# A change to a kernel

A Trainium2 kernel in raw Bass. Each change is traced through the code before it is run; then its result is given, and at the end why.

## The inputs

From the reference program:

~~~python
kernel_name = 'mk_conv_seq_d1_conv_nhwc256_r2_3cfb64'
_drawn_inputs = setup_inputs
def setup_inputs(seed: int=0):
    np.random.seed(seed)
    _w = jnp.asarray
    def _rec_inputs():
        import jax
        import jax.numpy as jnp
        _gk = jax.random.key(seed)
        x = -0.0003929 + 0.9999 * jax.random.normal(jax.random.fold_in(_gk, 1), (16, 32, 32, 128), jnp.float32)
        return x
    x = _rec_inputs()
    def _L0_conv_setup():
        import math
        import jax, jax.numpy as jnp
        import numpy as np
        B, H, W, C = (16, 32, 32, 128)
        _POS = [(-1, -1), (-1, 0), (-1, 1), (0, -1), (0, 0), (0, 1), (1, -1), (1, 0), (1, 1)]
        def _local_attn(hn, w_qkv, b_qkv):
            Bb, Hh, Ww, Cc = hn.shape
            qkv = jnp.einsum('bhwc,dc->bhwd', hn, w_qkv) + b_qkv
            q, k, v = jnp.split(qkv, 3, axis=-1)
            kp = jnp.pad(k, ((0, 0), (1, 1), (1, 1), (0, 0)))
            vp = jnp.pad(v, ((0, 0), (1, 1), (1, 1), (0, 0)))
            scale = 1.0 / math.sqrt(Cc)
            scores = jnp.stack([(q * kp[:, 1 + dy:1 + dy + Hh, 1 + dx:1 + dx + Ww, :]).sum(-1) for dy, dx in _POS], axis=-1) * scale
            w = jax.nn.softmax(scores, axis=-1)
            out = jnp.zeros_like(v)
            for i, (dy, dx) in enumerate(_POS):
                out = out + w[..., i:i + 1] * vp[:, 1 + dy:1 + dy + Hh, 1 + dx:1 + dx + Ww, :]
            return out
        key = jax.random.key(seed)
        ks = jax.random.split(key, 6)
        return {'h': jax.random.normal(ks[0], (B, H, W, C), jnp.float32), 'w_perc': jax.random.normal(ks[1], (3 * C, 1, 3, 3), jnp.float32) * 0.1, 'b_perc': jnp.zeros((3 * C,), jnp.float32), 'w_up1': jax.random.normal(ks[2], (2 * C, 3 * C, 1, 1), jnp.float32) * 0.02, 'b_up1': jnp.zeros((2 * C,), jnp.float32), 'w_up2': jax.random.normal(ks[3], (C, 2 * C, 1, 1), jnp.float32) * 0.02, 'b_up2': jnp.zeros((C,), jnp.float32), 'w_qkv': jax.random.normal(ks[4], (3 * C, C), jnp.float32) * 0.02, 'b_qkv': jnp.zeros((3 * C,), jnp.float32)}
    _L0_conv_all = _L0_conv_setup()
    _L0_conv_in = {k: v for k, v in _L0_conv_all.items() if k in ('w_perc', 'b_perc', 'w_up1', 'b_up1', 'w_up2', 'b_up2', 'w_qkv', 'b_qkv')}
    del _L0_conv_all
    return {'x': x, 'L0_conv_w_perc': _L0_conv_in['w_perc'], 'L0_conv_b_perc': _L0_conv_in['b_perc'], 'L0_conv_w_up1': _L0_conv_in['w_up1'], 'L0_conv_b_up1': _L0_conv_in['b_up1'], 'L0_conv_w_up2': _L0_conv_in['w_up2'], 'L0_conv_b_up2': _L0_conv_in['b_up2'], 'L0_conv_w_qkv': _L0_conv_in['w_qkv'], 'L0_conv_b_qkv': _L0_conv_in['b_qkv']}
def setup_inputs(seed=0):
    import zlib
    import numpy as np
    out = dict(_drawn_inputs(seed))
    spreads = {'L0_conv_b_perc': (0.0, 0.8),
     'L0_conv_b_up1': (0.0, 0.524),
     'L0_conv_b_up2': (0.0, 0.1),
     'L0_conv_b_qkv': (0.0, 0.1)}
    factors = {'L0_conv_w_perc': 3.011, 'L0_conv_w_up1': 2.804}
    for name, (base, spread) in spreads.items():
        noise = np.random.default_rng([zlib.crc32(name.encode()), seed]).standard_normal(out[name].shape)
        drawn = base * np.exp(spread * noise) if base else spread * noise
        out[name] = jnp.asarray(drawn.astype(out[name].dtype))
    for name, factor in factors.items():
        out[name] = (out[name] * factor).astype(out[name].dtype)
    return out
~~~

## The kernel

This version passes the check below. Parts that the changes do not touch are left out, as marked.

~~~python
from contextlib import ExitStack
import numpy as np
import concourse.bass as bass
from concourse import mybir
from concourse.alu_op_type import AluOpType as ALU
ACT = mybir.ActivationFunctionType
AX = mybir.AxisListType
F32 = mybir.dt.float32
F32R = mybir.dt.float32r
BF16 = mybir.dt.bfloat16
P = 128
B, H, W, C = 16, 32, 32, 128
PIX = H * W
TR = P // W
T = H // TR
CH = 512
NCH = PIX // CH
HID = 2 * C
# ... lines 19 to 23 left out
VT = C + 1
# ... lines 25 to 27 left out
WIN = W // K4
S = H * WIN
NJ = 6
ROWW = WIN + 2
PLANE = H * ROWW
M_PLACE = {1: (0, 0), 3: (0, S), 2: (1, 0), 4: (1, S), 0: (2, 0), 5: (2, S)}
M_ORDER = (1, 3, 2, 4, 0, 5)
T_PLACE = {j: i for i, j in enumerate(M_ORDER)}
# ... lines 36 to 59 left out
def build(nc, x_planes, x_rows, w_perc, b_perc, w1_c, b_up1, w2_c, b_up2, wqk_c, wv_c, b_qkv, ident_bf_c,
          mask_c, zero_c, out):
    with ExitStack() as ctx:
        def sb(name, shape, dt=F32):
            return ctx.enter_context(nc.sbuf_tensor(name, shape, dt))
        def sem(name):
            return ctx.enter_context(nc.semaphore(name))
        def psum(name, banks):
            return ctx.enter_context(nc.psum_tensor(name, [P, banks, CH], F32))
        m_ps = psum("m_ps", 3)
        s_ps = psum("s_ps", 2)
        work = psum("work", 3)
# ... lines 72 to 74 left out
        bp = sb("bp", [P, 3])
        b1 = sb("b1", [P, 2])
        b2 = sb("b2", [P, 1])
        bqk = sb("bqk", [P, 2])
        bv = sb("bv", [P, C])
        w1T = sb("w1T", [P, 3, HID])
        w2T = sb("w2T", [P, 2 * C])
        wqk_in = sb("wqk_in", [P, 2, C])
        wv_in = sb("wv_in", [P, C])
        wvT = sb("wvT", [P, VT])
        wqk = sb("wqk", [P, C])
# ... lines 86 to 89 left out
        b1eff = sb("b1eff", [P, 2])
        bq_s = sb("bq_s", [P, 1])
        wg = sb("wg", [P, 3, 3, 3])
        primer = sb("primer", [P, 1])
        whi = sb("whi", [P, NJ, 3, HID], F32R)
        wlo = sb("wlo", [P, NJ, 3, HID], F32R)
# ... lines 96 to 101 left out
        thi = sb("thi", [P, 2, NJ, S], F32R)
        tlo = sb("tlo", [P, 2, NJ, S], F32R)
        m13 = sb("m13", [P, CH])
        ps_sb = sb("ps_sb", [P, CH])
        ru_sb = sb("ru_sb", [P, CH])
# ... lines 107 to 110 left out
        w2hi = sb("w2hi", [P, 2 * C], F32R)
        w2lo = sb("w2lo", [P, 2 * C], F32R)
        h_hi = sb("h_hi", [P, PIX], F32R)
        h_lo = sb("h_lo", [P, PIX], F32R)
        wqk_hi = sb("wqk_hi", [P, C], F32R)
        wqk_lo = sb("wqk_lo", [P, C], F32R)
        h_around = sb("h_around", [P, 2, W + PIX + W])
# ... lines 118 to 142 left out
        acc = [m_ps[:, :, 0:HID], by_row(work_flat[:, 0:3 * HID]), by_row(s_flat[:, 0:3 * HID])]
# ... lines 144 to 151 left out
        biases_in = sem("biases_in")
# ... lines 153 to 156 left out
        zeroed = sem("zeroed")
        wt_ready = sem("wt_ready")
        wt_copied = sem("wt_copied")
        b1_ready = sem("b1_ready")
        b1_done = sem("b1_done")
        z_base_done = sem("z_base_done")
        filters_done = sem("filters_done")
        diag_done = sem("diag_done")
# ... lines 165 to 170 stand in the diff
        whi_done = sem("whi_done")
        wlo_done = sem("wlo_done")
        wlo_dve_done = sem("wlo_dve_done")
        primed = sem("primed")
        bq_wide_done = sem("bq_wide_done")
        consts_done = sem("consts_done")
        m_ready = sem("m_ready")
# ... lines 178 to 182 left out
        thi_done = sem("thi_done")
        m13_done = sem("m13_done")
# ... lines 185 to 190 left out
        ps_done = sem("ps_done")
        ru_done = sem("ru_done")
        y_part_done = sem("y_part_done")
        y_done = sem("y_done")
        h_done = sem("h_done")
        v_done = sem("v_done")
# ... lines 197 to 205 left out
        tlo_done = sem("tlo_done")
# ... lines 207 to 209 left out
        w2hi_done = sem("w2hi_done")
        wa_hi_done = sem("wa_hi_done")
        wa_lo_done = sem("wa_lo_done")
        w2lo_done = sem("w2lo_done")
# ... lines 214 to 219 left out
        def p_blocks(row, tiles=range(T)):
            for dk in range(3):
                shift, near = divmod(row + dk - 1, TR)
                first, end = max(tiles[0], -shift), min(tiles[-1] + 1, T - shift)
# ... lines 224 to 243 left out
        def v_bank(n, part):
            if is_last(n):
                return (m_ps[:, 2, :], work[:, 1, :], m_ps[:, 0, :])[part]
            return work[:, (1, 2, 0)[part], :]
        def o_bank(n, g):
            if isinstance(n, int) and n >= B:
                return ((work[:, 2, :], work[:, 0, :]), (m_ps[:, 1, :], m_ps[:, 2, :]),
                        (work[:, 1, :], m_ps[:, 0, :]))[n - B][g]
# ... lines 252 to 257 stand in the diff
        @block.sync
        def _(sp):
            def load(dst, src, **kw):
                sp.dma_start(dst, src, **kw).then_inc(weights_in, 16)
            def load_planes(n, par):
                sp.dma_start(xp[:, par, :, :, :].rearrange("p k r w -> p (k r w)"), x_planes[n]).then_inc(
                    x_loaded[par], 16)
            def load_rows(n, par):
                sp.dma_start(xr[:, par, :], x_rows[n]).then_inc(xr_loaded[par], 16)
            sp.dma_start(w1T[:, :, :].rearrange("p m d -> p (m d)"), w1_c).then_inc(first_in, 16)
            load_planes(0, 0)
            load(w2T[:, :], w2_c)
            load(wqk_in[:, :, :].rearrange("p j c -> p (j c)"), wqk_c)
# ... lines 271 to 276 stand in the diff
            load_rows(0, 0)
            load_rows(1, 1)
            def store_out(n):
                for g in range(2):
                    sp.wait_ge(o_done, n * 2 - 5 + g)
                    sp.dma_start(out[n - 3][:, g * CH:(g + 1) * CH],
                                 o_sb[:, g * CH:(g + 1) * CH]).then_inc(stored[g], 16)
            def store_late():
                for i, (n, g) in enumerate(LATE):
                    sp.wait_ge(o_done, (B - 3) * 2 + i + 1)
# ... lines 287 to 292 left out
            def body(n, par, conv, attn, store, more):
# ... lines 294 to 297 left out
                if attn and (not isinstance(n, int) or n + 1 < B):
                    sp.wait_ge(h_done, n * 2)
                    load_rows(n + 1, 1 - par)
                if store and from_image(n, 3):
                    store_out(n)
            steady(sp, body, store_late)
            for g in range(2):
                sp.wait_ge(stored[g], 16 * (B + g))
        @block.tensor
        def _(pe):
# ... lines 308 to 317 stand in the diff
                for dy in range(3):
                    pe.wait_ge(diag_done, 3 * dy + 3)
                    for m in range(3):
                        last = pe.matmul(acc[1][:, dy, :], diag[:, m, dy, :], w1T[:, m, :], start=(m == 0),
                                         stop=(m == 2))
                last.then_inc(tap1_done, 1)
            def small_weights():
                pe.wait_ge(weights_in, 16 * N_W)
                wq, wk = wqk_in[:, 0, :], wqk_in[:, 1, :]
                pe.matmul(work[:, 2, P:2 * P], wq, wk, start=True, stop=True)
                pe.matmul(work[:, 2, 2 * P:2 * P + 1], wq, bqk[:, 1:2], start=True, stop=True)
                pe.matmul(work[:, 2, 2 * P + 1:2 * P + 2], wk, bqk[:, 0:1], start=True, stop=True)
                pe.wait_ge(biases_in, 48)
                for g in range(2):
                    for m in range(3):
                        last = pe.matmul(work[:, 2, g:g + 1], w1T[:, m, g * P:(g + 1) * P], bp[:, m:m + 1],
# ... lines 334 to 342 stand in the diff
                b, col = M_PLACE[j]
# ... lines 344 to 365 stand in the diff
                pe.wait_ge(hhi_done, n * 2 - 1)
                pe.wait_ge(hlo_done, n * 2 - 1)
                if from_image(n, 2):
                    pe.wait_ge(z_done, n * 4 - 4)
                for c in range(NCH):
                    add(c, w2hi, 0, hid_hi, start=True, stop=False)
                    add(c, w2lo, 0, hid_hi, start=False, stop=False)
                    add(c, w2hi, 0, hid_lo, start=False, stop=False)
                pe.wait_ge(hhi_done, n * 2)
                for c in range(NCH):
                    add(c, w2hi, 1, hid_hi, start=False, stop=False)
                    add(c, w2lo, 1, hid_hi, start=False, stop=False)
                pe.wait_ge(hlo_done, n * 2)
                for c in range(NCH):
                    add(c, w2hi, 1, hid_lo, start=False, stop=True).then_inc(up_ready, 1)
            def project_q(n, hp, c, b):
                cols = slice(W + c * CH, W + (c + 1) * CH)
                pe.matmul(work[:, b, :], wqk[:, :], h_of(n - 1, hp)[:, cols], start=True, stop=True).then_inc(q_ready, 1)
# ... lines 384 to 394 left out
            def project_v(n, hp, part):
                for u, i in enumerate(V_PARTS[part]):
                    last = pe.matmul(v_bank(n, part)[:, u * VT:(u + 1) * VT], h_of(n - 1, hp)[:, W + i * P:W + (i + 1) * P], wvT[:, :],
                                     start=True, stop=True)
                last.then_inc(v_ready, 1)
            def score(n, hp, g):
                s = s_bank(g)[:, :, 0:NEAR]
                for u in range(4):
                    for row in range(TR):
                        q = ((4 * g + u) * TR + row) * W
                        last = pe.matmul(s[row * W:(row + 1) * W, u, :], q_sb[:, q:q + W],
                                         h_of(n - 1, hp)[:, q:q + NEAR], start=True, stop=True,
                                         skip_group_check=True)
                last.then_inc(s_ready, 1)
            def values(n, hp, g):
# ... lines 410 to 416 left out
                for i, first, end in blocks:
                    above = i * TR - 1
                    last = pe.matmul(o_bank(n, g)[:, (first - g * half) * W:(end - g * half) * W], v_of(n - 3, hp)[:, i, :],
# ... lines 420 to 422 left out
            def last_attention():
# ... lines 424 to 458 left out
                pe.wait_ge(v_done, n * 3)
                pe.wait_ge(z_done, n * 4)
                pe.wait_ge(rmax_done, n * 8 - 4)
                for g, fillers in enumerate((5, 3)):
                    for _ in range(fillers):
                        pe.matmul(s_ps[:, 0, 0:S], whi[:, M_ORDER[0], 0, 0:P], thi[:, 0, 0, :], start=True, stop=True)
                    pe.wait_ge(pt_done, (n - 2) * PLACED + 12 + 6 * g)
                    pe.wait_ge(pt_dve_done, 12 + 6 * g)
                    values(n + 2, 1, g)
            def body(n, par, conv, attn, store, more):
                def units(*which):
# ... lines 470 to 484 stand in the diff
                    pe.wait_ge(wa_lo_done, 1)
                    pe.wait_ge(zeroed, 5)
# ... lines 487 to 499 stand in the diff
                    pe.wait_ge(h_done, n * 2)
                    for part in range(3):
                        project_v(n, 1 - par, part)
# ... lines 503 to 528 stand in the diff
                if isinstance(n, int) and n == 0:
                    act.wait_ge(b1_done, 1)
                if from_image(n, 1):
                    act.wait_ge(hlo_done, n * 2 + (half - 1))
                nc.scalar.activation(hid[:, half, :].rearrange("p (r k s) -> p k r s", k=K4, s=WIN),
                                     y[:, half, :, :].rearrange("p k (r s) -> p k r s", s=WIN), ACT.Gelu,
                                     bias=b1eff[:, half:half + 1]).then_inc(hid_done, 1)
            def high_hid(n, half):
                act.wait_ge(hid_done, n * 2 + (half + 1))
                if from_image(n, 1):
                    act.wait_ge(up_ready, n * 2)
                nc.scalar.copy(hid_hi[:, half, :], hid[:, half, :]).then_inc(hhi_done, 1)
            def first_products(i):
                for dy in range(3):
                    nc.scalar.activation(acc[i][:, dy, :], w1T[:, 0, :], ACT.Copy,
                                         scale=wg[:, 0, dy, i:i + 1]).then_inc(first_done, 1)
            def prime_gelu():
                nc.scalar.activation(primer[:, :], w1T[:, 0, 0:1], ACT.Gelu).then_inc(primed, 1)
# ... lines 547 to 554 stand in the diff
            act.wait_ge(ident_in, 16)
            for dy in range(3):
                for m in range(3):
                    nc.scalar.activation(diag[:, m, dy, :], ident_bf[:, :], ACT.Copy,
                                         scale=wg[:, m, dy, 1:2]).then_inc(diag_done, 1)
            act.wait_ge(acc_done, 6)
# ... lines 561 to 581 stand in the diff
            def place_p(n, par, rows):
                if isinstance(n, int) and n == 2:
                    act.wait_ge(zeroed, 5)
                act.wait_ge(ptc_done, n * 2 - 2)
                if from_image(n, 4):
                    act.wait_ge(o_ready, n * 2 - 6)
                for row in rows:
                    place(par, row)
            def exp(n, i):
                act.wait_ge(rmax_done, n * 8 + (i - 7))
                nc.scalar.activation(p_sb[:, i, 0:KEYS], p_sb[:, i, 0:KEYS], ACT.Exp, bias=negmax[:, i:i + 1],
                                     scale=-1.0, accum_out=p_sum[:, i:i + 1]).then_inc(p_done, 1)
            def high_h(n, hp, c):
                act.wait_ge(h_done, n * 2 + (c - 1))
                if from_image(n, 2):
                    act.wait_ge(q_ready, n * 2 - 2)
                nc.scalar.copy(h_hi[:, c * CH:(c + 1) * CH],
                               h_of(n - 1, hp)[:, W + c * CH:W + (c + 1) * CH]).then_inc(h_hi_done, 1)
            def take_q(n, c):
                act.wait_ge(q_ready, n * 2 + (c - 1))
                sums = work[:, 0 if c == 0 else 2, :] if is_last(n) else s_ps[:, c, :]
                nc.scalar.activation(q_sb[:, c * CH:(c + 1) * CH], sums,
                                     ACT.Identity, bias=bq_s[:, :]).then_inc(q_done, 1)
# ... lines 605 to 614 left out
            def last():
# ... lines 616 to 622 left out
                for i in range(T):
                    exp(n, i)
                for g in range(2):
                    act.wait_ge(ptc_done, n * 2 + (g - 1))
                    if g == 0:
                        act.wait_ge(o_ready, n * 2 - 4)
# ... lines 629 to 634 stand in the diff
                    take_m13(n, 0)
# ... lines 636 to 644 stand in the diff
                    for c in range(NCH):
# ... lines 646 to 653 stand in the diff
                if conv:
                    take_m13(n, 1)
# ... lines 656 to 665 stand in the diff
            steady(act, body, last)
        @block.vector
        def _(dve):
            dve.wait_ge(filters_in, 16)
# ... lines 670 to 674 left out
            def transform_ab(n, par):
                d1, d2, d3, d4 = (xp[:, par, k, :, 1:WIN + 1] for k in range(K4))
                dve.wait_ge(x_loaded[par], n * 8 + (8 if par else 16))
                if from_image(n, 1):
                    dve.wait_ge(tlo_done, n * 2)
                nc.vector.scalar_tensor_tensor(out=rows(ab[:, 0, :]), in0=d2, scalar=-4.0, in1=d4, op0=ALU.mult,
                                               op1=ALU.add).then_inc(ab_done, 1)
                nc.vector.scalar_tensor_tensor(out=rows(ab[:, 1, :]), in0=d1, scalar=-4.0, in1=d3, op0=ALU.mult,
                                               op1=ALU.add).then_inc(ab_done, 1)
            def transform(n, par):
                dve.wait_ge(fcge_done, n * 3 + 3)
                f, c, g, e = fc[:, 0, :], fc[:, 1, :], ge[:, 0, :], ge[:, 1, :]
                for j, a, by, b in ((3, f, 2.0, c), (4, f, -2.0, c), (0, g, 4.0, c), (5, f, -4.0, e)):
                    nc.vector.scalar_tensor_tensor(out=t[:, T_PLACE[j], :], in0=a, scalar=by, in1=b, op0=ALU.mult,
                                                   op1=ALU.add).then_inc(td_done, 1)
            def low_t(n, par):
                for i, part in enumerate(T_PARTS):
                    dve.wait_ge(thi_done, n * 2 + (i + 1))
                    nc.vector.tensor_tensor(tlo[:, par, part, :], t[:, part, :], thi[:, par, part, :].bitcast(F32),
                                            ALU.subtract).then_inc(tlo_done, 1)
            def low_h(n, hp):
                for c in range(NCH):
                    cols = slice(c * CH, (c + 1) * CH)
                    dve.wait_ge(h_hi_done, n * 2 + (c - 1))
                    if from_image(n, 2):
                        dve.wait_ge(q_ready, n * 2 - 2)
                    nc.vector.tensor_tensor(h_lo[:, cols], h_of(n - 1, hp)[:, W + c * CH:W + (c + 1) * CH],
                                            h_hi[:, cols].bitcast(F32), ALU.subtract).then_inc(h_lo_done, 1)
            def low_weights(j, k):
                dve.wait_ge(whi_done, k)
                nc.vector.tensor_tensor(wlo[:, j, :, :], weff[j], whi[:, j, :, :].bitcast(F32),
                                        ALU.subtract).then_inc(wlo_dve_done, 1)
            def low_end(j, tap, by, k):
                dve.wait_ge(whi_done, k)
                nc.vector.scalar_tensor_tensor(out=wlo[:, j, :, :], in0=tap, scalar=by,
                                               in1=whi[:, j, :, :].bitcast(F32), op0=ALU.mult,
                                               op1=ALU.subtract).then_inc(wlo_dve_done, 1)
            for k, i in enumerate(TAPS):
                for m in (1, 2):
                    for dy in range(3):
# ... lines 715 to 719 left out
                        nc.vector.scalar_tensor_tensor(out=to[:, dy, :], in0=w1T[:, m, :],
                                                       scalar=wg[:, m, dy, i:i + 1], in1=acc[i][:, dy, :],
                                                       op0=ALU.mult, op1=ALU.add).then_inc(acc_done, 1)
# ... lines 723 to 727 left out
            dve.wait_ge(acc_done, 12)
            nc.vector.tensor_tensor(sum02, tap0, acc[2], ALU.add).then_inc(sums_done, 1)
            dve.wait_ge(tap1_done, 1)
            dve.wait_ge(sums_done, 1)
            nc.vector.tensor_tensor(weff[1], sum02, acc[1], ALU.add).then_inc(weff_done, 1)
# ... lines 733 to 768 stand in the diff
                    dve.wait_ge(hid_done, n * 2 + (half - 1))
                p, s, r, u = ps_sb[:, 0:S], ps_sb[:, S:CH], ru_sb[:, 0:S], ru_sb[:, S:CH]
                dve.wait_ge(ps_done, n * 2 + i)
                nc.vector.tensor_tensor(y[:, half, 0, :], p, s, ALU.add).then_inc(y_part_done, 1)
                nc.vector.scalar_tensor_tensor(out=y[:, half, 2, :], in0=s, scalar=4.0, in1=p, op0=ALU.mult,
                                               op1=ALU.add).then_inc(y_part_done, 1)
                dve.wait_ge(ru_done, n * 2 + i)
                nc.vector.scalar_tensor_tensor(out=y[:, half, 3, :], in0=u, scalar=8.0, in1=r, op0=ALU.mult,
                                               op1=ALU.add).then_inc(y_part_done, 1)
# ... lines 778 to 787 stand in the diff
                first, end = tiles[0], tiles[-1] + 1
                sums = v_bank(n, part)[:, 0:len(tiles) * VT].rearrange("p (t c) -> p t c", c=VT)
                dve.wait_ge(v_ready, n * 3 + (part - 2))
                nc.vector.tensor_tensor(v_of(n - 1, hp)[:, first:end, :], sums[:, :, 0:C],
                                        bv[:, :].unsqueeze(1).to_broadcast([P, len(tiles), C]),
                                        ALU.add).then_inc(v_done, 1)
            def add_zero_keys(n, g):
# ... lines 795 to 805 left out
            def row_max(n, hp, g, part):
                dve.wait_ge(z_done, n * 4 + (2 * g - 2))
                if part is not None:
                    take_v(n, hp, part)
                for u in range(4):
                    i = 4 * g + u
                    nc.vector.tensor_tensor_reduce(out=p_sb[:, i, 0:KEYS], in0=s_bank(g)[:, u, 0:KEYS],
                                                   in1=mask_bf[:, g + u, :], scale=-1.0, scalar=-NEG, op0=ALU.add,
                                                   op1=ALU.min, accum_out=negmax[:, i:i + 1]).then_inc(rmax_done, 1)
            def sums(n, g):
                tiles = slice(4 * g, 4 * g + 4)
                dve.wait_ge(p_done, n * 8 + (4 * g - 4))
                nc.vector.reciprocal(rsum[:, tiles], p_sum[:, tiles]).then_inc(rsum_done, 1)
            def turn_p(n, g):
# ... lines 820 to 838 left out
            def finish_last_y():
                dve.wait_ge(m_ready, B * 6)
                dve.wait_ge(y_part_done, B * 8 - 1)
                sums = m_ps[:, 2, :].rearrange("p (k s) -> p k s", k=2)
                for c in range(NCH):
                    rows = slice(c * S // 2, (c + 1) * S // 2)
                    y03 = y[:, 1, 0:4:3, rows]
                    nc.vector.tensor_tensor(y03, y03, sums[:, :, rows], ALU.add).then_inc(y_done, 1)
            def last():
# ... lines 848 to 882 left out
            def add_last_h():
                n, hp = B + 2, 1
                dve.wait_ge(o_ready, n * 2 - 4)
                for a in range(2):
                    cols = slice(CH + a * CH // 2, CH + (a + 1) * CH // 2)
                    nc.vector.tensor_tensor(o_of(n - 3)[:, cols], o_bank(n, 1)[:, a * CH // 2:(a + 1) * CH // 2],
                                            h_of(n - 3, hp)[:, W + cols.start:W + cols.stop],
                                            ALU.add).then_inc(o_done, 1)
            def sum_h(n, par, parts=range(NCH)):
# ... lines 892 to 894 left out
                for c in parts:
                    cols = slice(c * CH, (c + 1) * CH)
                    dve.wait_ge(up_ready, n * 2 + (c - 1))
                    nc.vector.scalar_tensor_tensor(out=h_of(n - 1, 1 - par)[:, W + c * CH:W + (c + 1) * CH],
# ... lines 899 to 919 stand in the diff
                if attn:
                    low_h(n, 1 - par)
# ... lines 922 to 931 stand in the diff
                if before_last(n):
                    combine_y(n, 1)
                    finish_last_y()
                    sums(n, 1)
                    for g in range(2):
                        turn_p(n, g)
# ... lines 938 to 949 left out
        def _(pool):
# ... lines 951 to 955 left out
            def differences(n, par):
# ... lines 957 to 968 left out
            def sums_ab(n):
                pool.wait_ge(ab_done, n * 2 + 2)
                nc.gpsimd.tensor_tensor(t[:, T_PLACE[1], :], ab[:, 0, :], ab[:, 1, :], ALU.add).then_inc(tp_done, 1)
                nc.gpsimd.tensor_tensor(t[:, T_PLACE[2], :], ab[:, 0, :], ab[:, 1, :],
                                        ALU.subtract).then_inc(tp_done, 1)
            def low_t(n, par, i):
                part = T_PARTS[i]
                pool.wait_ge(thi_done, n * 2 + (i + 1))
                nc.gpsimd.tensor_tensor(tlo[:, par, part, :], t[:, part, :], thi[:, par, part, :].bitcast(F32),
                                        ALU.subtract).then_inc(tlo_done, 1)
            def low_hid(n, half):
                pool.wait_ge(hhi_done, n * 2 + (half + 1))
                if from_image(n, 1):
                    pool.wait_ge(up_ready, n * 2)
                nc.gpsimd.tensor_tensor(hid_lo[:, half, :], hid[:, half, :], hid_hi[:, half, :].bitcast(F32),
                                        ALU.subtract).then_inc(hlo_done, 1)
# ... lines 985 to 990 left out
            differences(0, 0)
            sums_ab(0)
            for i in range(len(T_PARTS)):
                low_t(0, 0, i)
            pool.wait_ge(whi_done, 1)
            pool.wait_ge(end0_done, 1)
# ... lines 997 to 1013 stand in the diff
                        normalise(n, c)
            def last():
                for g in range(2):
                    normalise(B, g)
            steady(pool, body, last)
# ... lines 1019 to 1052 left out
~~~

## The check

Each version is built for the chip and then run in the instruction-level simulator with its race detector on. The run must end, and the outputs must be finite and agree with the reference within bounds. A version can fail by a data race, a semaphore race, a deadlock, NaN or inf, wrong values, a read of memory that it has not written, or a refusal by the build. The simulator fills memory that was never written with NaN and refuses most reads of bytes that still belong to an earlier tile. The race detector takes semaphore waits and drains, with what follows from them, as order. Queue order serves between TensorE's matmuls and transposes, except in the row-tile case below; on another engine it does not order a compute instruction's write after an earlier compute instruction's read, whatever the distance. It also counts as data races, when nothing orders them, two engines on one PSUM bank and 32-partition quadrant, reads included; two matmuls from different row tiles of one tiling mode into one bank and quadrant; and two Pool instructions in which different Q7 cores both read or both write the same 16 partitions, the cores being counted from each operand's start partition. A wait on an engine's compute instruction covers its earlier compute instructions. Most reads of SBUF or PSUM bytes last written under another tensor's name are refused, padding included.

## Change 1, to the kernel above

~~~diff
--- before.py
+++ after.py
@@ -165,6 +165,7 @@
         tap1_done = sem("tap1_done")
         first_done = sem("first_done")
         acc_done = sem("acc_done")
+        warm_done = sem("warm_done")
         sums_done = sem("sums_done")
         weff_done = sem("weff_done")
         end0_done = sem("end0_done")
@@ -252,6 +253,15 @@
             return s_ps[:, g, :]
         def s_bank(g):
             return s_ps[:, g, :].rearrange("p (t k) -> p t k", k=STEP)
+        def is_image(n, i):
+            return isinstance(n, int) and n == i
+        def m_bank(n, half, b):
+            if is_image(n, 0):
+                return ((m_ps[:, 0, :], m_ps[:, 1, :], s_ps[:, 0, :]),
+                        (work[:, 2, :], m_ps[:, 2, :], s_ps[:, 1, :]))[half][b]
+            return m_ps[:, b, :]
+        def m_count(n, half, b):
+            return 2 * b + half + 1 if is_image(n, 0) else n * 6 + (3 * half + b + 1)
         def from_image(n, base):
             return not isinstance(n, int) or n >= base
         block = ctx.enter_context(nc.Block())
@@ -271,6 +281,10 @@
             load(wv_in[:, :], wv_c)
             load(bqk[:, :], b_qkv[0:2 * C].rearrange("(j p) -> p j", p=P), allow_slow_non_contiguous=True)
             load(bv[:, :], b_qkv[2 * C:3 * C].partition_broadcast(P))
+            sp.dma_start(bp[:, :], b_perc.rearrange("(c m) -> c m", m=3)).then_inc(biases_in, 16)
+            sp.dma_start(b1[:, :], b_up1.rearrange("(h p) -> p h", p=P),
+                         allow_slow_non_contiguous=True).then_inc(biases_in, 16)
+            sp.dma_start(b2[:, :], b_up2.rearrange("(p a) -> p a", a=1)).then_inc(biases_in, 16)
             load(mask_bf[:, :, :], mask_c)
             load(zeros[:, :, :], zero_c)
             load_planes(1, 1)
@@ -308,10 +322,6 @@
             def keep_busy(count):
                 for _ in range(count):
                     pe.matmul(work[:, 2, HID + 8:CH], w1T[:, 0, 0:P], w1T[:, 0, 8:HID], start=True, stop=True)
-            def between_units(count):
-                for _ in range(count):
-                    pe.matmul(m_ps[:, 0, S:CH], whi[:, M_ORDER[0], 0, 0:P], thi[:, 0, 0, :], start=True, stop=True,
-                              skip_group_check=True)
             def middle_tap():
                 pe.wait_ge(first_in, 16)
                 keep_busy(5)
@@ -334,9 +344,22 @@
                                          start=(m == 0), stop=(m == 2))
                 last.then_inc(b1_ready, 1)
                 pe.wait_ge(bq_wide_done, 1)
-                keep_busy(5)
                 pe.matmul(work[:, 2, 2 * P + 2:2 * P + 3], bq_wide[:, :], bqk[:, 1:2], start=True,
                           stop=True).then_inc(wt_ready, 1)
+                for _ in range(4):
+                    last = pe.matmul(m_ps[:, 2, S:CH], w1T[:, 0, 0:P], w1T[:, 0, 0:S], start=True, stop=True)
+                last.then_inc(warm_done, 1)
+            def products(n, par, half, j):
+                b, col = M_PLACE[j]
+                bank = m_bank(n, half, b)
+                steps = [(dy, a, c) for dy in (1, 0, 2) for a, c in ((whi, thi), (whi, tlo), (wlo, thi))]
+                for s, (dy, a, c) in enumerate(steps):
+                    first, end = max(0, (1 - dy) * WIN), min(S, S + (1 - dy) * WIN)
+                    by = (dy - 1) * WIN
+                    last = pe.matmul(bank[:, col + first:col + end], a[:, j, dy, half * P:(half + 1) * P],
+                                     c[:, par, T_PLACE[j], first + by:end + by], start=(s == 0),
+                                     stop=(s == len(steps) - 1), skip_group_check=True)
+                return last
             def unit(n, par, i):
                 half, i = divmod(i, NJ)
                 j = M_ORDER[i]
@@ -344,22 +367,37 @@
                 if half == 0 and i in (0, 4):
                     pe.wait_ge(thi_done, n * 2 + (1 if i == 0 else 2))
                     pe.wait_ge(tlo_done, n * 2 + (1 if i == 0 else 2))
-                if col == 0 and (half == 1 or from_image(n, 1)):
+                if col == 0 and half == 0 and is_image(n, 1):
+                    pe.wait_ge((m13_done, ru_done, ru_done)[b], (1, 1, 2)[b])
+                elif col == 0:
                     pe.wait_ge((m13_done, ru_done, y_done)[b], n * 2 + half)
-                if isinstance(n, int) and n == 0 and half == 0:
-                    if j == 0:
-                        pe.wait_ge(wlo_done, 1)
-                    else:
-                        pe.wait_ge(wlo_dve_done, {1: 1, 3: 2, 2: 3, 4: 4, 5: 5}[j])
-                steps = [(dy, a, c) for dy in (1, 0, 2) for a, c in ((whi, thi), (whi, tlo), (wlo, thi))]
-                for s, (dy, a, c) in enumerate(steps):
-                    first, end = max(0, (1 - dy) * WIN), min(S, S + (1 - dy) * WIN)
-                    by = (dy - 1) * WIN
-                    last = pe.matmul(m_ps[:, b, col + first:col + end], a[:, j, dy, half * P:(half + 1) * P],
-                                     c[:, par, T_PLACE[j], first + by:end + by], start=(s == 0),
-                                     stop=(s == len(steps) - 1), skip_group_check=True)
+                last = products(n, par, half, j)
                 if col:
                     last.then_inc(m_ready, 1)
+            def first_image():
+                pe.wait_ge(thi_done, 1)
+                pe.wait_ge(tlo_done, 1)
+                pe.wait_ge(wlo_dve_done, 1)
+                products(0, 0, 0, 1)
+                pe.wait_ge(thi_done, 2)
+                pe.wait_ge(tlo_done, 2)
+                pe.wait_ge(wlo_dve_done, 2)
+                products(0, 0, 0, 5)
+                pe.wait_ge(consts_done, 2)
+                pe.wait_ge(wt_copied, 3)
+                pe.wait_ge(wa_hi_done, 1)
+                pe.wait_ge(b1_done, 1)
+                products(0, 0, 1, 1)
+                products(0, 0, 1, 5)
+                for j, k in ((3, 3), (2, 4), (4, 5)):
+                    pe.wait_ge(wlo_dve_done, k)
+                    for half in range(2):
+                        last = products(0, 0, half, j)
+                        if j != 2:
+                            last.then_inc(m_ready, 1)
+                pe.wait_ge(wlo_done, 1)
+                for half in range(2):
+                    products(0, 0, half, 0).then_inc(m_ready, 1)
             def up(n):
                 def add(c, w, half, h, **kw):
                     return pe.matmul(up_bank(n, c), w[:, half * C:(half + 1) * C], h[:, half, c * CH:(c + 1) * CH], **kw)
@@ -470,15 +508,13 @@
                     if conv:
                         for i in which:
                             unit(n, par, i)
-                if isinstance(n, int) and n == 0:
+                if is_image(n, 0):
                     middle_tap()
                     small_weights()
-                    units(0)
-                    between_units(12)
-                    units(1, 4, 2, 3)
-                else:
-                    units(0, 1, 2, 3)
-                if isinstance(n, int) and n == 1:
+                    first_image()
+                    return
+                units(0, 1, 2, 3)
+                if is_image(n, 1):
                     pe.wait_ge(wt_copied, 3)
                     pe.wait_ge(w2hi_done, 1)
                     pe.wait_ge(w2lo_done, 1)
@@ -487,13 +523,15 @@
                 if attn and from_image(n, 3):
                     for g in range(2):
                         values(n, 1 - par, g)
-                if isinstance(n, int) and n == 0:
-                    units(5)
+                units(4, 5)
+                if is_image(n, 1):
+                    units(6, 7, 8)
+                    up(n)
+                    units(9, 10, 11)
                 else:
-                    units(4, 5)
-                if attn:
-                    up(n)
-                units(6, 7, 8)
+                    if attn:
+                        up(n)
+                    units(6, 7, 8)
                 if attn:
                     for c in range(NCH):
                         project_q_parts(n, c)
@@ -503,26 +541,23 @@
                     for g in range(2):
                         pe.wait_ge(q_done, n * 2 + (g - 1))
                         score(n, 1 - par, g)
-                units(9, 10, 11)
+                if not is_image(n, 1):
+                    units(9, 10, 11)
             steady(pe, body, last_attention)
         @block.scalar
         def _(act):
             act.dma_start(wp[:, :, :, :], w_perc.rearrange("(c m) a y x -> c m (a y) x", m=3)).then_inc(filters_in, 16)
             act.dma_start(ident_bf[:, :], ident_bf_c).then_inc(ident_in, 16)
-            act.dma_start(bp[:, :], b_perc.rearrange("(c m) -> c m", m=3)).then_inc(biases_in, 16)
-            act.dma_start(b1[:, :], b_up1.rearrange("(h p) -> p h", p=P),
-                          allow_slow_non_contiguous=True).then_inc(biases_in, 16)
-            act.dma_start(b2[:, :], b_up2.rearrange("(p a) -> p a", a=1)).then_inc(biases_in, 16)
             def high_t(n, par):
                 act.wait_ge(td_done, n * 4 + 4)
                 act.wait_ge(tp_done, n * 2 + 2)
                 for part in T_PARTS:
                     nc.scalar.copy(thi[:, par, part, :], t[:, part, :]).then_inc(thi_done, 1)
             def take_m13(n, half):
-                act.wait_ge(m_ready, n * 6 + (3 * half + 1))
+                act.wait_ge(m_ready, m_count(n, half, 0))
                 if half or from_image(n, 1):
                     act.wait_ge(ru_done, n * 2 + half)
-                nc.scalar.copy(m13[:, :], m_ps[:, 0, :]).then_inc(m13_done, 1)
+                nc.scalar.copy(m13[:, :], m_bank(n, half, 0)).then_inc(m13_done, 1)
             def gelu(n, half):
                 act.wait_ge(y_part_done, n * 8 + (4 * half + 4))
                 act.wait_ge(y_done, n * 2 + (half + 1))
@@ -547,8 +582,9 @@
             def prime_exp():
                 act.wait_ge(primed, B + 1)
                 nc.scalar.activation(primer[:, :], w1T[:, 0, 0:1], ACT.Exp).then_inc(primed, 1)
+            act.wait_ge(zeroed, 1)
+            nc.scalar.activation(primer[:, :], h_around[:, 0, 0:1], ACT.Gelu).then_inc(primed, 1)
             act.wait_ge(first_in, 16)
-            prime_gelu()
             act.wait_ge(filters_done, 1)
             for i in TAPS:
                 first_products(i)
@@ -561,21 +597,24 @@
             nc.scalar.mul(whi[:, 0, :, :], tap0, -1.5).then_inc(whi_done, 1)
             nc.scalar.mul(end0, tap0, -1.5).then_inc(end0_done, 1)
             high_t(0, 0)
-            for i, j in enumerate((1, 3, 2, 4)):
-                act.wait_ge(weff_done, i + 1)
+            def high_weights(k, j):
+                act.wait_ge(weff_done, k)
                 nc.scalar.copy(whi[:, j, :, :], weff[j]).then_inc(whi_done, 1)
-                if j == 3:
-                    nc.scalar.mul(whi[:, 5, :, :], acc[2], -6.0).then_inc(whi_done, 1)
+            high_weights(1, 1)
+            act.wait_ge(acc_done, 12)
+            nc.scalar.mul(whi[:, 5, :, :], acc[2], -6.0).then_inc(whi_done, 1)
             act.wait_ge(wt_ready, 1)
             act.wait_ge(b1_ready, 1)
             wa = work[:, 2, :]
-            nc.scalar.copy(wvT[:, 0:C], wv_in[:, :]).then_inc(wt_copied, 1)
-            nc.scalar.copy(w2hi[:, :], w2T[:, :]).then_inc(w2hi_done, 1)
             nc.scalar.mul(wqk[:, :], wa[:, C:2 * C], SCALE).then_inc(wt_copied, 1)
             nc.scalar.mul(wvT[:, C:VT], wa[:, 2 * C:2 * C + 1], -SCALE).then_inc(wt_copied, 1)
             nc.scalar.mul(wqk_hi[:, :], wa[:, C:2 * C], SCALE).then_inc(wa_hi_done, 1)
             nc.scalar.mul(bq_s[:, :], wa[:, 2 * C + 1:2 * C + 2], SCALE).then_inc(consts_done, 1)
             nc.scalar.mul(bqk_s[:, :], wa[:, 2 * C + 2:2 * C + 3], -SCALE).then_inc(consts_done, 1)
+            nc.scalar.copy(wvT[:, 0:C], wv_in[:, :]).then_inc(wt_copied, 1)
+            for k, j in ((2, 3), (3, 2), (4, 4)):
+                high_weights(k, j)
+            nc.scalar.copy(w2hi[:, :], w2T[:, :]).then_inc(w2hi_done, 1)
             def place(hp, row, tiles=range(T)):
                 for rows, there, cols, to_rows, to_there, to_cols in p_blocks(row, tiles):
                     nc.scalar.copy(pt[to_rows, hp, to_there, to_cols], ptc[rows, there, cols]).then_inc(pt_done, 1)
@@ -629,6 +668,48 @@
                     for row in (0, 1):
                         place(1, row, range(4 * g, 4 * g + 4))
             def body(n, par, conv, attn, store, more):
+                if is_image(n, 0):
+                    take_m13(0, 0)
+                    high_t(1, 1)
+                    take_m13(0, 1)
+                    gelu(0, 0)
+                    high_hid(0, 0)
+                    prime_gelu()
+                    return
+                if is_image(n, 1):
+                    take_m13(1, 0)
+                    gelu(0, 1)
+                    high_hid(0, 1)
+                    take_m13(1, 1)
+                    for c in range(NCH):
+                        high_h(1, 0, c)
+                    for c in range(NCH):
+                        take_q(1, c)
+                    high_t(2, 0)
+                    gelu(1, 0)
+                    high_hid(1, 0)
+                    gelu(1, 1)
+                    for i in range(T):
+                        exp(1, i)
+                    prime_gelu()
+                    return
+                if is_image(n, 2):
+                    high_hid(1, 1)
+                    take_m13(2, 0)
+                    place_p(2, 0, (0, 1, 2))
+                    for c in range(NCH):
+                        high_h(2, 1, c)
+                    place_p(2, 0, (3,))
+                    for c in range(NCH):
+                        take_q(2, c)
+                    high_t(3, 1)
+                    gelu(2, 0)
+                    take_m13(2, 1)
+                    high_hid(2, 0)
+                    for i in range(T):
+                        exp(2, i)
+                    prime_gelu()
+                    return
                 if attn:
                     gelu(n - 1, 1)
                 if conv:
@@ -636,9 +717,7 @@
                 if attn:
                     high_hid(n - 1, 1)
                 if store:
-                    place_p(n, par, (0, 1))
-                if store:
-                    place_p(n, par, (2, 3))
+                    place_p(n, par, (0, 1, 2, 3))
                 if more:
                     high_t(n + 1, 1 - par)
                 if attn:
@@ -646,8 +725,6 @@
                         high_h(n, 1 - par, c)
                 if conv:
                     gelu(n, 0)
-                if isinstance(n, int) and n == 1:
-                    act.wait_ge(consts_done, 2)
                 if attn:
                     for c in range(NCH):
                         take_q(n, c)
@@ -656,10 +733,7 @@
                 if more:
                     high_hid(n, 0)
                 if attn:
-                    for i in range(4):
-                        exp(n, i)
-                if attn:
-                    for i in range(4, T):
+                    for i in range(T):
                         exp(n, i)
                 if conv:
                     prime_gelu()
@@ -733,36 +807,34 @@
             nc.vector.scalar_tensor_tensor(out=mix02, in0=tap0, scalar=0.25, in1=acc[2], op0=ALU.mult,
                                            op1=ALU.add).then_inc(sums_done, 1)
             low_weights(1, 2)
+            low_end(5, acc[2], -6.0, 3)
+            dve.wait_ge(biases_in, 48)
+            dve.wait_ge(consts_done, 2)
+            dve.wait_ge(wt_copied, 2)
+            dve.wait_ge(wa_hi_done, 1)
+            nc.vector.tensor_tensor(b1eff[:, :], work[:, 2, 0:2], b1[:, :], ALU.add).then_inc(b1_done, 1)
             dve.wait_ge(sums_done, 2)
+            dve.wait_ge(warm_done, 1)
             nc.vector.scalar_tensor_tensor(out=weff[3], in0=acc[1], scalar=-0.5, in1=mix02, op0=ALU.mult,
                                            op1=ALU.subtract).then_inc(weff_done, 1)
             nc.vector.tensor_tensor(weff[2], sum02, acc[1], ALU.subtract).then_inc(weff_done, 1)
-            low_weights(3, 3)
             dve.wait_ge(weff_done, 3)
             nc.vector.scalar_tensor_tensor(out=weff[4], in0=acc[1], scalar=0.5, in1=mix02, op0=ALU.mult,
                                            op1=ALU.subtract).then_inc(weff_done, 1)
+            low_weights(3, 4)
             low_weights(2, 5)
             low_weights(4, 6)
-            low_end(5, acc[2], -6.0, 4)
-            dve.wait_ge(biases_in, 48)
-            dve.wait_ge(w2hi_done, 1)
-            nc.vector.tensor_tensor(w2lo[:, :], w2T[:, :], w2hi[:, :].bitcast(F32), ALU.subtract).then_inc(w2lo_done, 1)
-            dve.wait_ge(consts_done, 2)
-            dve.wait_ge(wt_copied, 3)
-            dve.wait_ge(wa_hi_done, 1)
-            nc.vector.tensor_tensor(wqk_lo[:, :], wqk[:, :], wqk_hi[:, :].bitcast(F32), ALU.subtract).then_inc(wa_lo_done, 1)
-            nc.vector.tensor_tensor(b1eff[:, :], work[:, 2, 0:2], b1[:, :], ALU.add).then_inc(b1_done, 1)
             nc.vector.tensor_scalar(z_base[:, :, :], zeros[:, :, :], bqk_s[:, 0:1], None,
                                     ALU.add).then_inc(z_base_done, 1)
             dve.wait_ge(z_base_done, 1)
             def combine(n, half):
                 i = half + 1
                 dve.wait_ge(m13_done, n * 2 + i)
-                dve.wait_ge(m_ready, n * 6 + (3 * half + 2))
+                dve.wait_ge(m_ready, m_count(n, half, 1))
                 if half or from_image(n, 1):
                     dve.wait_ge(y_part_done, n * 8 + 4 * half)
-                nc.vector.tensor_tensor(ps_sb[:, :], m13[:, :], m_ps[:, 1, :], ALU.add).then_inc(ps_done, 1)
-                nc.vector.tensor_tensor(ru_sb[:, :], m13[:, :], m_ps[:, 1, :], ALU.subtract).then_inc(ru_done, 1)
+                nc.vector.tensor_tensor(ps_sb[:, :], m13[:, :], m_bank(n, half, 1), ALU.add).then_inc(ps_done, 1)
+                nc.vector.tensor_tensor(ru_sb[:, :], m13[:, :], m_bank(n, half, 1), ALU.subtract).then_inc(ru_done, 1)
             def combine_y(n, half):
                 i = half + 1
                 if from_image(n, 1):
@@ -778,10 +850,10 @@
                 nc.vector.scalar_tensor_tensor(out=y[:, half, 1, :], in0=u, scalar=2.0, in1=r, op0=ALU.mult,
                                                op1=ALU.add).then_inc(y_part_done, 1)
             def finish_y(n, half):
-                dve.wait_ge(m_ready, n * 6 + (3 * half + 3))
+                dve.wait_ge(m_ready, m_count(n, half, 2))
                 dve.wait_ge(y_part_done, n * 8 + (4 * half + 3))
                 y03 = y[:, half, 0:4:3, :]
-                nc.vector.tensor_tensor(y03, y03, m_ps[:, 2, :].rearrange("p (k s) -> p k s", k=2),
+                nc.vector.tensor_tensor(y03, y03, m_bank(n, half, 2).rearrange("p (k s) -> p k s", k=2),
                                         ALU.add).then_inc(y_done, 1)
             def take_v(n, hp, part):
                 tiles = V_PARTS[part]
@@ -899,21 +971,70 @@
                                                    in0=up_bank(n, c), scalar=b2[:, 0:1],
                                                    in1=xr[:, 1 - par, cols], op0=ALU.add,
                                                    op1=ALU.add).then_inc(h_done, 1)
+            def softmax_front(n, par):
+                take_v(n, 1 - par, 0)
+                for g in range(2):
+                    add_zero_keys(n, g)
+                    row_max(n, 1 - par, g, g + 1)
             def body(n, par, conv, attn, store, more):
+                if is_image(n, 0):
+                    transform_ab(1, 1)
+                    transform(1, 1)
+                    combine(0, 0)
+                    low_t(1, 1)
+                    combine_y(0, 0)
+                    finish_y(0, 0)
+                    combine(0, 1)
+                    combine_y(0, 1)
+                    finish_y(0, 1)
+                    return
+                if is_image(n, 1):
+                    combine(1, 0)
+                    combine_y(1, 0)
+                    transform_ab(2, 0)
+                    finish_y(1, 0)
+                    sum_h(1, 1)
+                    low_h(1, 0)
+                    transform(2, 0)
+                    combine(1, 1)
+                    low_t(2, 0)
+                    combine_y(1, 1)
+                    finish_y(1, 1)
+                    softmax_front(1, 1)
+                    for g in range(2):
+                        sums(1, g)
+                        turn_p(1, g)
+                    return
+                if is_image(n, 2):
+                    transform_ab(3, 1)
+                    combine(2, 0)
+                    sum_h(2, 0)
+                    low_h(2, 1)
+                    transform(3, 1)
+                    combine_y(2, 0)
+                    finish_y(2, 0)
+                    low_t(3, 1)
+                    softmax_front(2, 0)
+                    combine(2, 1)
+                    sums(2, 0)
+                    combine_y(2, 1)
+                    finish_y(2, 1)
+                    turn_p(2, 0)
+                    sums(2, 1)
+                    turn_p(2, 1)
+                    return
                 if more:
                     transform_ab(n + 1, 1 - par)
                 if conv:
                     combine(n, 0)
-                if attn and from_image(n, 3):
+                if attn:
                     for g in range(2):
                         add_h(n, 1 - par, g)
                 if more:
                     transform(n + 1, 1 - par)
-                if not from_image(n, 3) and attn:
-                    sum_h(n, par)
                 if conv:
                     combine_y(n, 0)
-                if from_image(n, 3) and attn:
+                if attn:
                     sum_h(n, par)
                 if conv:
                     finish_y(n, 0)
@@ -922,10 +1043,7 @@
                 if more:
                     low_t(n + 1, 1 - par)
                 if attn:
-                    take_v(n, 1 - par, 0)
-                    for g in range(2):
-                        add_zero_keys(n, g)
-                        row_max(n, 1 - par, g, g + 1)
+                    softmax_front(n, par)
                     sums(n, 0)
                 if conv:
                     combine(n, 1)
@@ -997,17 +1115,31 @@
             nc.gpsimd.tensor_tensor(wlo[:, 0, :, :], end0, whi[:, 0, :, :].bitcast(F32),
                                     ALU.subtract).then_inc(wlo_done, 1)
             differences(1, 1)
+            pool.wait_ge(w2hi_done, 1)
+            nc.gpsimd.tensor_tensor(w2lo[:, :], w2T[:, :], w2hi[:, :].bitcast(F32), ALU.subtract).then_inc(w2lo_done, 1)
+            pool.wait_ge(wt_copied, 1)
+            pool.wait_ge(wa_hi_done, 1)
+            nc.gpsimd.tensor_tensor(wqk_lo[:, :], wqk[:, :], wqk_hi[:, :].bitcast(F32),
+                                    ALU.subtract).then_inc(wa_lo_done, 1)
             def body(n, par, conv, attn, store, more):
-                if more:
-                    sums_ab(n + 1)
-                if attn:
-                    low_hid(n - 1, 1)
+                if is_image(n, 0):
+                    sums_ab(1)
+                    differences(2, 0)
+                    pool.wait_ge(y_part_done, 8)
+                    low_hid(0, 0)
+                    return
+                if is_image(n, 1):
+                    low_hid(0, 1)
+                    sums_ab(2)
+                else:
+                    if more:
+                        sums_ab(n + 1)
+                    if attn:
+                        low_hid(n - 1, 1)
                 if conv and (not isinstance(n, int) or n + 2 < B):
                     pool.wait_ge(tlo_done, n * 2 + 4)
                     differences(n + 2, par)
                 if more:
-                    if not from_image(n, 1):
-                        pool.wait_ge(y_done, n * 2 + 2)
                     low_hid(n, 0)
                 for c in range(NCH):
                     if attn:
~~~

### Trace

1. Hunks, in order.
- Semaphore `warm_done` is added.
- `is_image`, `m_bank` and `m_count` are added. Image 0 uses m_ps 0, m_ps 1, s_ps 0 for half 0 and work 2, m_ps 2, s_ps 1 for half 1.
- The loads of `bp`, `b1`, `b2` move from the ACT queue to SP (`biases_in`).
- PE: `between_units` and one `keep_busy(5)` go; four warm matmuls into m_ps 2 columns S:CH, `products`, `first_image` and new waits for image 1 arrive; image 1 runs units 6-8 before `up`.
- ACT: the primer reads `h_around`, the weight order changes, and bodies 0, 1, 2 are written out. The `consts_done` wait before `take_q` goes.
- DVE: `low_end(5)` and `b1eff` move early, `w2lo` and `wqk_lo` leave, and bodies 0-2 are written out.
- Pool: takes `w2lo` and `wqk_lo`; body 0 runs `differences(2, 0)` without the `tlo_done` wait.

2. Weight order. ACT raises `whi_done` for j = 0, 1, 5, 3, 2, 4. DVE uses `low_weights(1, 2)`, `low_end(5, acc[2], -6.0, 3)`, then (3, 4), (2, 5), (4, 6); these match. `weff` is written in order 1, 3, 2, 4 and `high_weights` waits 1, 2, 3, 4 for that order. `wlo_dve_done` is thus 1 to 5 for j = 1, 5, 3, 2, 4, as `first_image` waits. `wlo_done` covers j = 0. Closed.

3. Image 0 counts. `m_ready` rises after j=3 half 0 (1), half 1 (2), j=4 (3, 4), j=0 (5, 6). `m_count` gives 2b+half+1: bank 0 waits 1, 2; bank 1 waits 3, 4; bank 2 waits 5, 6. Each group's nine matmuls end before the next opens, and the first has dy=1, covering all S columns, so a `start` that clears the bank's bits spoils no open sum. Closed.

4. Do image 0's banks still hold other data? m_ps 0 is written after `wlo_dve_done` 1, behind DVE's tap sums. s_ps 0 and 1 hold `acc[2]`; its last readers are ACT's `whi[:, 5]` and DVE's `low_end`, both behind `wlo_dve_done` 2, which PE waits for. work 2 is read by ACT constants and by `b1eff`; PE waits `consts_done` 2, `wt_copied` 3, `wa_hi_done` 1 and `b1_done` 1. `acc[1]` occupies 768 columns, work 0 and half of work 1, so work 2 is clear of it. `b1eff` itself waits `consts_done` 2, so ACT and DVE do not meet in work 2. Closed.

5. Warm matmuls in m_ps 2. `acc[0]` has its dy=2 row there. ACT's first products precede `diag_done` 9, on which PE waited. What orders DVE's sums over `acc[0]` before them? The candidate is `pe.wait_ge(bq_wide_done, 1)`; its producer is left out, and DVE has left-out lines just after the tap loop's instruction. `tap0` and `sum02` must be SBUF, since the Trainium skill's PSUM page allows VectorE one PSUM tensor input and each is added to an `acc`. On the other side `dve.wait_ge(warm_done, 1)` stands before the write of `weff[3]`, so later reuse is ordered. One side remains open on unseen lines.

6. `weff[4]` now precedes `low_weights(3, 4)`. Could it overwrite `weff[3]`? In the old order the read came first with no wait for it before the write, which the detector would have flagged; they are separate. `weff_done` 3 orders it after the reads made for `weff[2]`. Closed.

7. Image 1 bank waits. Bank 0: `m13_done` 1 is the read of m_ps 0. Bank 1: `ru_done` 1 is `combine(0, 0)` reading m_ps 1. Bank 2: m_ps 2 was half 1's bank 1, read by `combine(0, 1)`, so `ru_done` 2 is right. For half 1 the counts are 3, 3, 3, met by `take_m13(1, 0)`, `combine(1, 0)`, `finish_y(1, 0)`. Closed.

8. `up(1)` and later writers of s_ps and work. Before it, units 6-8 waited `m13_done` 3 and `ru_done` 3. The first covers `take_m13(0, 1)` from work 2. The second is a DVE instruction after `finish_y(0, 0)` and `finish_y(0, 1)`, so both s_ps reads are covered whichever bank `up_bank` names. That closes it.

9. Deadlock, body 0. ACT's `take_m13(0, 0)` needs `m_ready` 1; PE needs DVE's preamble, which needs ACT constants behind `wt_ready` and `b1_ready`; those PE raises before its waits in `first_image`. Warm depends on none of the DVE lines that wait for it. Pool's `w2hi_done` wait follows `differences(1, 1)`, so transform 1 is not held. `high_t(1, 1)` needs `td_done` 8 and `tp_done` 4, both available. No cycle.

10. Deadlock, body 1. DVE `combine(1, 0)` needs `m13_done` 3 and `m_ready` 8, from units 0-3. `sum_h` needs `up_ready` 2; `up` needs `hhi_done` 2 and `hlo_done` 2, from ACT and Pool's early `low_hid(0, 1)`. `take_m13(1, 1)` needs `m_ready` 10 from unit 7, before `up`. `combine(1, 1)` needs `m_ready` 11 from unit 9, right after `up`. `low_t(2, 0)` needs `high_t(2, 0)`, after `take_q`, which needs only h products already made. No cycle.

11. Body 2. `place_p` waits `ptc_done` 2, from body 1's `turn_p`. `sum_h(2, 0)` needs `up_ready` 4; `hhi_done` 4 comes from `high_hid(1, 1)`, first on ACT, and `hlo_done` 4 follows on Pool. Unit 8 needs `ru_done` 5 and `combine(2, 0)` precedes `sum_h`. `combine(2, 1)` needs `m_ready` 17, from unit 9 after `score`, which needs `q_done`. `combine_y(2, 1)` needs `hid_done` 4. No cycle. `primed` still totals one plus one per image.

12. Removed `consts_done` wait before ACT's `take_q`: `bq_s` is written by ACT itself. PE waited `consts_done` 2 in `first_image`, then raised `q_ready`, on which `take_q` waits, so the order follows transitively. Closed.

13. Semaphore mix on `tlo_done`: Pool adds 2 for image 0, DVE later ones. `transform_ab(1, 1)` waits 2 first, so no wait can be met by the other's increments. Closed.

14. `differences(2, 0)` without `tlo_done` 4. It rewrites `fc` and `ge`, which `transform(1, 1)` reads on DVE. `sums_ab(1)` waits only `ab_done` 4, before that transform. Whether `differences` waits on `td_done` itself is in its left-out body; undecided. The primer's `zeroed` 1 likewise rests on which clear comes first, also left out.

15. Pool's new subtractions use SBUF operands, legal there; `wqk` and `wqk_hi` are awaited by `wt_copied` 1 and `wa_hi_done` 1, `w2hi` by its own semaphore. `biases_in` still reaches 48.

16. Weighing: every printed count and bank closes. The riskiest new accesses are `differences(2, 0)` and the warm write to m_ps 2, each a possible data race decided by unseen lines. The riskiest printed one, the s_ps and work reuse after image 0, is closed by the units 6-8 waits ahead of `up(1)`. The forecast is a pass, with a data race as the alternative.

Verdict before the run: it passes the check (chance of passing: 70 in 100).

### Result

The version failed with a data race.

~~~text
PsumBankConflict: PSUM bank conflict (core 0): Activation READ(s_ps) and the earlier DVE READ(s_ps) both use PSUM bank 3, partitions 0-31, and nothing orders them: the earlier instruction is DVE instruction #23 and engine Activation is only synchronized with DVE instructions through #22.
Prior Instruction I-2681 : DVE TensorScalarPtr out=[dt.float32@o_sb_set:[[1024, 128], [1, 768]]] in=[dt.float32@q_sb_set:[[1024, 128], [1, 768]], 0.25, dt.float32@s_ps_set:[[1024, 128], [1, 768]]] op0=AluOpType.mult reverse0=False op1=AluOpType.add reverse1=False apply_transpose=False is_tensor_scalar_addr=False is_scalar_tensor_tensor=True is_tensor_tensor_scan=False negate_second_output=False  update:S[sums_done]++1
Current Instruction I-2009 : ACT Activation wait:S[acc_done]>=12 out=[dt.float32r@whi_set+3840:[[4608, 128], [1, 768]]] in=[dt.float32@s_ps_set:[[1024, 128], [1, 768]], 0, -6, 0] func=ActivationFunctionType.Identity  update:S[whi_done]++1
~~~

## Trying a fix

The message says that Activation reads `s_ps` in bank 3 after `acc_done` 12 while DVE instruction #23 reads it too; Activation is ordered only behind DVE #22. The DVE read is `mix02`, with factor 0.25, `acc[2]` as `in1` and `sums_done` as its update. The Activation read is `whi[:, 5]`, the multiply by -6. Before the change, that multiply followed the wait for `weff_done` 2; `weff[3]` raises it after `sums_done` 2, so `mix02` was over. The change puts the multiply behind `high_weights(1, 1)`, whose `weff_done` 1 covers only `weff[1]`, just ahead of `mix02`. Step 4 orders PE behind both readers but not the readers against each other. A repair can order `mix02` before the multiply. Waiting for `sums_done` 2 there keeps the new weight order, and `low_end` already follows through `whi_done` 3.

~~~diff
--- before.py
+++ after.py
@@ -602,5 +602,5 @@
                 nc.scalar.copy(whi[:, j, :, :], weff[j]).then_inc(whi_done, 1)
             high_weights(1, 1)
-            act.wait_ge(acc_done, 12)
+            act.wait_ge(sums_done, 2)
             nc.scalar.mul(whi[:, 5, :, :], acc[2], -6.0).then_inc(whi_done, 1)
             act.wait_ge(wt_ready, 1)
~~~

`sums_done` 2 is raised by `mix02`, which follows both sums over `acc[2]` and the wait for `acc_done` 12, so the replaced wait stays covered. DVE reaches `mix02` before `low_weights(1, 2)`, its first printed wait on `whi_done`, so no cycle arises. The remaining risk is a fault that this one hid: `differences(2, 0)` overwriting `fc` and `ge` under `transform(1, 1)`, or the warm writes to `m_ps`, both resting on left-out lines. A pass is somewhat more likely than not. Chance of passing: 66 in 100.

The patched version failed with a data race.

~~~text
PsumBankConflict: PSUM bank conflict (core 0): PE WRITE(work) and the earlier DVE READ(work) both use PSUM bank 5, partitions 0-31, and nothing orders them: the earlier instruction is DVE instruction #96 and engine PE is only synchronized with DVE instructions through #95. Two engines may not access one 2048-byte PSUM bank within the same 32-partition quadrant at the same time, reads included and whether or not their bytes overlap (here partitions 0-127 on DVE and 0-127 on PE): the bank is one single-ported RAM per partition and the hardware does not arbitrate. On trn2 the NEFF runs to completion and NRT reports TRAINIUM_NC_ERROR_TYPE_PSUM_COLLISION (NRT_EXEC_COMPLETED_WITH_ERR, code 1004), a colliding read can return corrupted data and a colliding Activation or DVE write is mostly dropped; measured for every pairing of a PE write, an Activation read or write and a DVE read or write in one block, clean across quadrants and across banks. Order the two with a semaphore wait, or put them on different banks. (neuron-cc's scheduler fences such pairs, in a pass concourse does not run; Tile
~~~

### A second try, on top of the first

The first fault is gone; one that it hid shows. PE writes `work` in bank 5, which is work 0, after DVE #96 read it, and PE is ordered only through #95. The read is likely `take_v(1, 0, 2)`, since `v_bank` gives work 0 for part 2; the write is likely in `up(2)`. There PE waits for `z_done` 4, raised by `add_zero_keys(1, 1)`, directly ahead of that `take_v` in `softmax_front`. Before the change `combine(1, 1)` and `finish_y(1, 1)` followed the softmax, so the units' waits for `ru_done` 4 and `y_done` 4 covered the read. Body 1 now puts both ahead of it. Body 2 keeps `combine(2, 1)` behind `softmax_front`, so image 3 stays covered. A repair must order image 1's third `take_v` before `up(2)`: `v_done` 3.

~~~diff
--- before.py
+++ after.py
@@ -406,4 +406,6 @@
                 if from_image(n, 2):
                     pe.wait_ge(z_done, n * 4 - 4)
+                if is_image(n, 2):
+                    pe.wait_ge(v_done, 3)
                 for c in range(NCH):
                     add(c, w2hi, 0, hid_hi, start=True, stop=False)
~~~

Each image raises `v_done` three times, so 3 means that image 1's last value bank has been read. That read depends only on PE work of image 1, so no cycle forms, and image 2's increments need a later `v_ready`. Writers of `s_ps` in image 2 likely follow `h_done`, behind image 1's softmax. What could still fail is a further hidden race, such as `differences(2, 0)` under `transform(1, 1)`. A pass is more likely than not. Chance of passing: 75 in 100.

The patched version passed the check.

The pass confirms both orders under the detector; the patched version was not run on a chip. This cures the faults, giving up overlap of the multiply with `mix02` and of `up(2)` with image 1's last value read. That DVE #96 is image 1's third `take_v` and that `up(2)` writes the bank were inferred: the part of the message shown names neither instruction, and `up_bank` is in left-out lines. The pass fits both. "covers only `weff[1]`" omits DVE's earlier instructions. "Each image raises `v_done`" fails for image 0. "depends only on PE work" ignores ACT's `m13_done` 4, awaited by `combine(1, 1)`.

## Why change 1 failed

The deciding rule, given in the description of the check and on the Trainium skill's PSUM page, is that two engines on one bank and quadrant conflict even when both only read.

The second fault falls under the same rule, with a PE write after a DVE read. A wait covers the instruction that raises the count and those that DVE issued before it, and none after it.

That page measured ScalarE and VectorE reads of one bank raising `PSUM_COLLISION`, mostly with wrong data. On a chip the data read would be at risk whenever the two reads overlap; that was not run here.

The trace in hindsight. Step 4 missed the first fault, although what it says of PE's later write holds. It listed the last readers of `acc[2]` as "ACT's `whi[:, 5]` and DVE's `low_end`" and tested them only against PE's later write. It never tested ACT's read against DVE's other reads of the same banks, and it left out `mix02`, which has `in1=acc[2]`.

Step 2 had the moved line in hand: it lists j = 5 ahead of j = 3. It checked only the new semaphore counts, and did not ask what the wait on `weff_done` 2 used to cover. `low_end(5, acc[2], -6.0, 3)` is safe, because its `whi_done` 3 is raised by ACT's read.

Step 11 missed the second fault. It followed body 2 for deadlock and did not ask which waits ahead of `up(2)` still covered image 1's reads of `work`, once body 1 ran `finish_y(1, 1)` before `softmax_front(1, 1)`. Step 8 made that check for `up(1)`.

Step 16's "every printed count and bank closes" is therefore false. The two possible races it named, at `differences(2, 0)` and the warm write, are not the reported ones. No message names either, and the patched version passed with both unchanged.

To carry over. When a PSUM access is moved ahead of a semaphore wait, or the instruction that raises a count is moved ahead of such an access, list every other engine's access to that bank, reads included, and check that the remaining waits still cover each one that was covered before.
